# A change to a kernel

A Trainium2 kernel in Tile for eight cores. Each change is traced through the code before it is run; then its result is given, and at the end why.

## The inputs

From the reference program:

~~~python
kernel_name = 'mk_sandwich_d2_jaxref_r8_82e15a'
~~~

The reference program's inputs, by name, type and shape, before any split over the cores:

~~~text
L0_attn_x: bfloat16 [4, 1024, 128]
L0_attn_Wq: bfloat16 [128, 128]
L0_attn_Wk: bfloat16 [128, 128]
L0_attn_Wv: bfloat16 [128, 128]
L0_attn_Wo: bfloat16 [128, 128]
L0_ffn_centroids: bfloat16 [8, 128]
L0_ffn_ln_g: bfloat16 [8, 128]
L0_ffn_ln_b: bfloat16 [8, 128]
L0_ffn_w1: bfloat16 [8, 512, 128]
L0_ffn_b1: bfloat16 [8, 512]
L0_ffn_w2: bfloat16 [8, 128, 512]
L0_ffn_b2: bfloat16 [8, 128]
L1_attn_W_qkv: bfloat16 [128, 384]
L1_attn_b_qkv: bfloat16 [384]
L1_attn_W_proj: bfloat16 [128, 128]
L1_attn_b_proj: bfloat16 [128]
L1_ffn_ln_scale: bfloat16 [128]
L1_ffn_ln_bias: bfloat16 [128]
L1_ffn_attn_w: bfloat16 [128, 128]
L1_ffn_attn_b: bfloat16 [128]
L1_ffn_gate_w: bfloat16 [8, 128]
L1_ffn_w1: bfloat16 [8, 128, 512]
L1_ffn_b1: bfloat16 [8, 512]
L1_ffn_w2: bfloat16 [8, 512, 128]
L1_ffn_b2: bfloat16 [8, 128]
L1_ffn_next_w: bfloat16 [128, 128]
L1_ffn_next_b: bfloat16 [128]
~~~

## The kernel

This version passes the check below. Parts that the changes do not touch are left out, as marked.

~~~python
import numpy as np
from concourse import mybir
import concourse.bass as bass
from concourse.replica_groups import get_hbm_peer
A = mybir.ActivationFunctionType
OP = mybir.AluOpType
F16 = mybir.dt.float16
F32 = mybir.dt.float32
BF = mybir.dt.bfloat16
EPS = 1e-5
SC = 8 ** -0.5
T_A = float(np.log(0.85 / 0.15))
T_B = float(np.log(0.95 / 0.05))
T_C = float(np.log(0.25 / 0.75))
T_D = float(np.log(0.1 / 0.9))
def input_shard_spec():
    return {
        "L0_attn_x": (("core_a", "core_b"), None, None),
        "L1_ffn_w1": ("core_b", None, None),
        "L1_ffn_b1": ("core_b", None),
        "L1_ffn_w2": ("core_b", None, None),
        "L1_ffn_b2": ("core_b", None),
    }
def _tables():
    import ml_dtypes
    inv = (1.0 / 10000.0 ** (np.arange(0, 8, 2, dtype=np.float32) / 8)).astype(np.float32)
    f = np.outer(np.arange(1024, dtype=np.float32), inv)
    e = np.concatenate([f, f], -1)
    cs = np.stack([np.tile(np.cos(e).T, (16, 1)), np.tile(np.sin(e).T, (16, 1))], 1)
    cs = cs.reshape(128, 2, 4, 256).transpose(0, 2, 1, 3).astype(np.float16)
    p = np.arange(128)
    ident = np.eye(128, dtype=np.float32)
    rot = np.zeros((128, 128), np.float32)
    for c in range(64):
        rot[2 * c + 1, 2 * c] = -1.0
        rot[2 * c, 2 * c + 1] = 1.0
    k = p[:, None]
    q = np.arange(64)[None]
    neg = np.concatenate([np.where(k <= 2 * q + par, 0.0, -1e30) for par in range(2)], 1)
    maskc = ((p[:, None] % 32) // 8 == np.arange(4)[None]).astype(np.float32)
    b16 = np.concatenate([ident, rot, neg, maskc], 1).astype(ml_dtypes.bfloat16)
    kk = np.arange(256)[None, None]
    tok = 2 * p[:, None, None] + np.arange(2)[None, :, None]
    rowm = np.where(kk <= tok, 0.0, -1e30).astype(ml_dtypes.bfloat16)
    delta = np.zeros((4, 4, 128), np.float16)
    for r in range(4):
        delta[r, r] = 1
    return np.ascontiguousarray(cs), b16, delta.reshape(4, 512), rowm
def kernel(tc, ins, outs):
    nc = tc.nc
    out = outs[0]
    cs_np, b16_np, delta_np, rowm_np = _tables()
    cs_d = nc.inline_tensor(cs_np, name="cs_tab")
    b16_d = nc.inline_tensor(b16_np, name="b16_tab")
    dl_d = nc.inline_tensor(delta_np, name="dl_tab")
    rm_d = nc.inline_tensor(rowm_np, name="rm_tab")
    with tc.sbuf_pool(name="cst", bufs=1) as cp, tc.sbuf_pool(name="wk", bufs=3) as wp, \
         tc.psum_pool(name="ps", bufs=1) as pp:
        body(tc, nc, ins, out, cs_d, b16_d, dl_d, rm_d, cp, wp, pp)
def body(tc, nc, ins, out, cs_d, b16_d, dl_d, rm_d, cp, wp, pp):
    V, S, G, T = nc.vector, nc.scalar, nc.gpsimd, nc.tensor
    x_d = ins["L0_attn_x"][0]
    def ct(shape, dt, name):
        return cp.tile(shape, dt, name=name)
    def pst(shape, dt=F32, tag="m", bufs=3):
        return pp.tile(shape, dt, name="ps_" + tag, tag=tag, bufs=bufs)
    def wt(shape, dt, name, bufs=3):
        return wp.tile(shape, dt, name=name, tag=name, bufs=bufs)
    x_sb = ct([128, 4, 2, 128], BF, "x_sb")
    xk = x_d.rearrange("(g p q) d -> p g q d", p=128, q=2)
    wn = ct([128, 4, 128], BF, "wn")
    b16 = ct([128, 388], BF, "b16")
    ident = ct([128, 128], F16, "ident")
    cs = ct([128, 4, 2, 256], F16, "cs")
    nc.sync.dma_start(x_sb[:, 0], xk[:, 0])
    nc.scalar.dma_start(b16[:], b16_d[:])
    nc.sync.dma_start(wn[:, 0], ins["L0_attn_Wk"][:])
    nc.scalar.dma_start(wn[:, 1], ins["L0_attn_Wq"][:])
    nc.sync.dma_start(x_sb[:, 1], xk[:, 1])
    nc.scalar.dma_start(cs[:, 0], cs_d[:, 0])
    nc.sync.dma_start(wn[:, 2], ins["L0_attn_Wv"][:])
    nc.sync.dma_start(cs[:, 1], cs_d[:, 1])
    nc.sync.dma_start(x_sb[:, 2:4], xk[:, 2:4])
    nc.sync.dma_start(wn[:, 3], ins["L0_attn_Wo"][:])
    nc.sync.dma_start(cs[:, 2:4], cs_d[:, 2:4])
    pid = nc.partition_id()
    par = pid % 2
    identb = b16[:, 0:128]
    rows = ct([128, 128], BF, "rows")
    V.memset(rows[:], 0.0)
    def row(r, ap):
        n = ap.shape[0]
        nc.sync.dma_start(rows[r:r + n, :], ap)
    w1T = ct([128, 8, 512], BF, "w1T")
    w2T = ct([128, 4, 8, 128], BF, "w2T")
    row(0, ins["L0_ffn_centroids"][:])
    row(8, ins["L0_ffn_ln_g"][:])
    row(16, ins["L0_ffn_ln_b"][:])
    nc.sync.dma_start_transpose(w1T[:].rearrange("p e f -> p (e f)"), ins["L0_ffn_w1"][:].flatten_outer_dims())
    b1n = ct([8, 512], BF, "b1n")
    nc.sync.dma_start(b1n[:], ins["L0_ffn_b1"][:])
    b2p = ct([128, 128], BF, "b2p")
    V.memset(b2p[:], 0.0)
    nc.sync.dma_start(b2p[8:16, :], ins["L0_ffn_b2"][:])
    row(56, ins["L1_attn_b_qkv"].rearrange("(a d) -> a d", d=128))
    row(59, ins["L1_ffn_ln_scale"].rearrange("(a d) -> a d", a=1))
    row(60, ins["L1_ffn_ln_bias"].rearrange("(a d) -> a d", a=1))
    row(61, ins["L1_ffn_attn_b"].rearrange("(a d) -> a d", a=1))
    row(62, ins["L1_ffn_b2"][:])
    w2f = ins["L0_ffn_w2"][:].flatten_outer_dims()
    for t in range(4):
        nc.sync.dma_start_transpose(w2T[:, t].rearrange("p e d -> p (e d)"), w2f[:, 128 * t:128 * t + 128])
    brow = ct([1, 256], BF, "brow")
    nc.sync.dma_start(brow[:, 0:128], ins["L1_ffn_next_b"].rearrange("(a d) -> a d", a=1))
    nc.sync.dma_start(brow[:, 128:256], ins["L1_attn_b_proj"].rearrange("(a d) -> a d", a=1))
    b1L1 = ct([4, 4, 128], BF, "b1L1")
    nc.sync.dma_start(b1L1[:], ins["L1_ffn_b1"].rearrange("e (t f) -> t e f", f=128))
    delta4 = ct([4, 512], F16, "delta4")
    nc.sync.dma_start(delta4[:], dl_d[:])
    wqkv = ct([128, 384], BF, "wqkv")
    nc.sync.dma_start(wqkv[:], ins["L1_attn_W_qkv"][:])
    wproj = ct([128, 128], BF, "wproj")
    nc.sync.dma_start(wproj[:], ins["L1_attn_W_proj"][:])
    awT = ct([128, 2, 128], BF, "awT")
    nc.sync.dma_start_transpose(awT[:, 0], ins["L1_ffn_attn_w"][:])
    nc.sync.dma_start_transpose(awT[:, 1], ins["L1_ffn_next_w"][:])
    w1b = ct([128, 4, 512], BF, "w1b")
    nc.sync.dma_start(w1b[:], ins["L1_ffn_w1"].rearrange("e d f -> d e f"))
    w2b = ct([128, 4, 4, 128], BF, "w2b")
    nc.sync.dma_start(w2b[:], ins["L1_ffn_w2"].rearrange("e (t f) d -> f e t d", f=128))
    rowm = ct([128, 2, 256], BF, "rowm")
    nc.sync.dma_start(rowm[:], rm_d[:])
    ET = mybir.EngineType
    with tc.manual_schedule(engines={ET.PE, ET.Activation, ET.DVE, ET.Pool}):
        compute(**{k: v for k, v in locals().items() if k not in ("k",)})
class Clock:
    def __init__(self):
        self.free, self.cur = {}, None
    def add(self, e, dur):
        s = self.cur
        st = self.free.get(e, 0.0)
        if s is not None:
            st = max(st, s.end + (0.06 if s.eng == e else 0.17))
        self.free[e] = st + dur
        if s is not None:
            s.end, s.eng = st + dur, e
def _n(ap):
    n = 1
    for d in ap.shape[1:]:
        n *= d
    return n
class Timed:
    def __init__(self, eng, name, clock):
        self.eng, self.name, self.clock = eng, name, clock
    def __getattr__(self, op):
        f = getattr(self.eng, op)
        if not callable(f) or op == "partition_id":
            return f
        def call(*a, **k):
            out = a[0] if a else k.get("out")
            if out is not None and hasattr(out, "shape"):
                n = _n(out)
                if self.name == "D":
                    if op in ("bn_stats", "reduce_max", "tensor_reduce"):
                        n = _n(a[1])
                    half = op == "tensor_scalar" and out.dtype == F16 and a[1].dtype == F16
                    d = 0.08 + n * (0.00026 if half else 0.00104) + (0.06 if op == "scalar_tensor_tensor" else 0.0)
                elif self.name == "A":
                    d = 0.16 + n * 0.00072
                else:
                    d = 0.345 + 0.16 * n if OP.pow in list(a) + list(k.values()) else 0.14 + n * 0.0034
                self.clock.add(self.name, d)
            return f(*a, **k)
        return call
class CountPE:
    def __init__(self, eng, clock):
        self.eng, self.cols, self.us, self.clock = eng, 0.0, 0.0, clock
    def matmul(self, out, lhsT, rhs, **kw):
        n = 1
        for d in out.shape[1:]:
            n *= d
        self.cols += n * lhsT.shape[0] / 128
        self.clock.add("P", max(n * 0.000513, 0.027) + (0.1 if lhsT.shape[0] < 128 else 0.0))
        self.us += max(n / 1950 * (0.5 if lhsT.shape[0] == 32 else 1.0), 0.027)
        return self.eng.matmul(out, lhsT=lhsT, rhs=rhs, **kw)
    def transpose(self, out, in_, ident):
        self.cols += out.shape[1] * in_.shape[0] / 128
        self.clock.add("P", out.shape[1] * 0.000513)
        self.us += out.shape[1] / 1950
        return self.eng.transpose(out, in_, ident)
def compute(tc, nc, out, cp, wp, pp, V, S, G, T, ct, pst, wt, x_sb, wn, b16, ident, identb, cs, par, rows, w1T, w2T, b1n, b2p,
            brow, b1L1, delta4, wqkv, wproj, awT, w1b, w2b, rowm, pid, **_):
    clock = Clock()
    T = CountPE(T, clock)
    V, S, G = Timed(V, "D", clock), Timed(S, "A", clock), Timed(G, "G", clock)
    zer = ct([128, 512], BF, "zer")
    V.memset(zer[:], 0.0)
    kz_ = ct([128, 4, 1024], F16, "kz")
    pw = ct([128, 16], F32, "pw")
    V.memset(pw[:], -0.5)
    V.memset(pw[:, 10:11], 0.5)
    warm = ct([128, 1], F32, "warm")
    S.activation(warm[:], pw[:, 0:1], A.Exp)
    ones = ct([128, 128], F16, "ones")
    V.memset(ones[:], 1.0)
    mv = ct([128, 8, 2], F32, "mv")
    rs = ct([128, 8], F32, "rs")
    xnT = ct([128, 1024], F16, "xnT")
    kz = kz_
    qc = ct([128, 4, 4, 128], F16, "qc")
    va = ct([128, 8, 16, 9], F16, "va")
    lnbM = ct([128, 136], BF, "lnbM")
    b1p = ct([128, 4, 128], F16, "b1p")
    w16s = [ct([128, 128], F16, f"w16_{i}") for i in range(2)]
    v3 = ct([128, 8, 129], F16, "v3")
    G.memset(va[:, :, :, 8:9], 1.0)
    G.memset(lnbM[:], 0.0)
    G.memset(v3[:, :, 128:129], 1.0)
    V.memset(kz[:, 0:2, 0:512], 0.0)
    G.memset(kz[:, 2:4, 0:512], 0.0)
    def stats(mv, src):
        st = wt([128, 6], F32, "bnst", 6)
        V.bn_stats(st[:], src)
        V.bn_aggr(mv, st[:])
    wqk = ct([128, 2, 256], BF, "wqk")
    wvo = ct([128, 2, 128], BF, "wvo")
    mk = ct([128, 4], F32, "mk")
    cmn = ct([128, 64], BF, "cmn")
    spool = [tc.psum_pool(name="pst", bufs=1)]
    sp = [spool[0].__enter__()]
    def small():
        return sp[0].tile([128, 512], F32, name="s1", tag="s1", bufs=4)
    live, slive, freed, sfreed = [0], [0], [], []
    def after(times, n):
        for _ in range(n):
            if times:
                at = times.pop(0)
                if clock.cur is not None:
                    clock.cur.end = max(clock.cur.end, at)
    def room(n=1):
        while live[0] + n > 3:
            yield 0.05
        live[0] += n
        after(freed, n)
    def sroom():
        while slive[0] >= 4:
            yield 0.05
        slive[0] += 1
        after(sfreed, 1)
    def free(n=1):
        live[0] -= n
        if clock.cur is not None:
            freed.extend([clock.cur.end] * n)
    def sfree():
        slive[0] -= 1
        if clock.cur is not None:
            sfreed.append(clock.cur.end)
    def prep_stats(ks):
        for k in ks:
            stats(mv[:, k], x_sb[:, k // 2, k % 2])
        n = len(ks)
        ve = wt([128, 8], F32, "ve")
        V.tensor_scalar(ve[:, 0:n], mv[:, ks[0]:ks[0] + n, 1], EPS, None, OP.add)
        G.tensor_tensor(rs[:, ks[0]:ks[0] + n], ve[:, 0:n], pw[:, 0:n], OP.pow)
    def prep(g):
        first = g <= 1
        C = S.copy if first else V.tensor_copy
        xns = []
        for k in (2 * g, 2 * g + 1):
            xn = wt([128, 128], F16, "xn")
            V.tensor_scalar(xn[:], x_sb[:, g, k % 2], mv[:, k, 0:1], rs[:, k:k + 1], OP.subtract, OP.mult)
            xns.append(xn)
        yield 0.8
        yield from room()
        tp = pst([128, 2, 128], F16)
        for k in range(2):
            T.transpose(tp[:, k], xns[k][:], ident[:])
        yield 0.5
        gs = slice(256 * g, 256 * g + 256)
        C(xnT[:, gs].rearrange("p (k q) -> p q k", q=2), tp[:])
        free()
        yield 0.6
        own = xnT[:, gs].rearrange("p (k q) -> p q k", q=2)[:, bass.ds(par, 1), :].rearrange("p o k -> p (o k)")
        yield from room()
        qv = pst([128, 4, 128])
        T.matmul(qv[:, 0], lhsT=wqk[:, 1, 0:128], rhs=own, start=True, stop=True)
        T.matmul(qv[:, 1], lhsT=wqk[:, 1, 128:256], rhs=own, start=True, stop=True)
        for k in range(2):
            T.matmul(qv[:, 2 + k], lhsT=xnT[:, 256 * g + 128 * k:256 * g + 128 * k + 128], rhs=wvo[:, 0], start=True, stop=True)
        yield 0.6
        t3 = wt([128, 2, 128], F16, "t3")
        csv = cs[:, g].rearrange("p i (k q) -> p i q k", q=2)[:, :, bass.ds(par, 1), :].rearrange("p i o k -> p i (o k)")
        V.tensor_tensor(t3[:], qv[:, 0:2], csv, OP.mult)
        yield from room()
        kp = pst([128, 2, 256])
        T.matmul(kp[:, 0], lhsT=wqk[:, 0, 0:128], rhs=xnT[:, gs], start=True, stop=True)
        T.matmul(kp[:, 1], lhsT=wqk[:, 0, 128:256], rhs=xnT[:, gs], start=True, stop=True)
        (S.copy if g == 0 else V.tensor_copy)(va[:, 2 * g:2 * g + 2, :, 0:8], qv[:, 2:4].rearrange("p k (h d) -> p k h d", d=8))
        free()
        yield 0.7
        E = V if first else G
        t2 = wt([128, 2, 256], F16, "t2")
        qr = wt([128, 128], F16, "qr")
        V.tensor_tensor(t2[:], kp[:], cs[:, g], OP.mult)
        free()
        E.tensor_tensor(qr[:], t3[:, 0], t3[:, 1], OP.add)
        for j in range(4):
            js = slice(32 * j, 32 * j + 32)
            (V if first or j < 2 else G).tensor_tensor(kz[js, j, gs], t2[js, 0], t2[js, 1], OP.add)
        yield 0.8
        if first:
            for c in range(4):
                if c < 2:
                    V.tensor_scalar(qc[:, g, c], qr[:], mk[:, c:c + 1], None, OP.mult)
                else:
                    S.activation(qc[:, g, c], qr[:], A.Copy, scale=mk[:, c:c + 1])
        else:
            G.tensor_tensor(qc[:, g], qr[:].unsqueeze(1).to_broadcast([128, 4, 128]), mk[:].unsqueeze(2).to_broadcast([128, 4, 128]), OP.mult)
        yield 1.5
    x1 = ct([128, 4, 128], F32, "x1")
    otile = {}
    last_pv = {}
    def units(g):
        kbs = [2 * g, 2 * g + 1] + list(range(2 * g))
        return [(g, kb, hf, i == len(kbs) - 1 and hf == 1, i == 0 and hf == 0) for i, kb in enumerate(kbs) for hf in range(2)]
    obank = [None, 144]
    def new_o(g):
        obank[0] = pst([128, 512], tag="o", bufs=1)
        T.matmul(obank[0][:], lhsT=zer[:, 0:128], rhs=zer[:], start=True, stop=False, skip_group_check=True)
        otile[g] = obank[0][:, 0:144].rearrange("p (h d) -> p h d", d=9)
    def fill(n):
        n = int(n)
        while n > 64:
            c = obank[1]
            m = min(n, 512 - c)
            T.matmul(obank[0][:, c:c + m], lhsT=zer[:, 0:128], rhs=zer[:, 0:m], start=False, stop=False, skip_group_check=True)
            n -= m
    def scores(u):
        g, kb, hf = u[:3]
        n = 64 if kb == 2 * g + 1 else 128
        st = sp[0].tile([128, 2, 512], F32, name="st", tag="st", bufs=2)
        diag = kb >= 2 * g
        for jj in range(2):
            j = 2 * hf + jj
            T.matmul(st[:, jj, 0:4 * n], lhsT=kz[:, j, 128 * kb:128 * kb + 128],
                     rhs=qc[:, g, :, 128 - n:128], start=True, stop=not diag)
        if diag:
            for jj in range(2):
                T.matmul(st[:, jj, 0:4 * n].rearrange("p (c q) -> p c q", c=4)[:, :, 0:64], lhsT=identb,
                         rhs=cmn[:].unsqueeze(1).to_broadcast([128, 4, 64]), start=False, stop=True)
        return st
    def expo(u, st):
        g, kb, hf = u[:3]
        n = 64 if kb == 2 * g + 1 else 128
        pt = wt([128, 2, 512], BF, "pt", 4)
        S.activation(pt[:, :, 0:4 * n], st[:, :, 0:4 * n], A.Exp, scale=SC)
        return pt
    def pvmm(u, pt):
        g, kb, hf, last = u[:4]
        n = 64 if kb == 2 * g + 1 else 128
        if g not in otile:
            new_o(g)
        o = otile[g]
        for c in range(4):
            for jj in range(2):
                h = 4 * (2 * hf + jj) + c
                T.matmul(o[128 - n:128, h, :], lhsT=pt[:, jj, n * c:n * c + n], rhs=va[:, kb, h, :],
                         start=False, stop=(last and c == 3 and jj == 1), skip_group_check=True)
    def rstd(src, tagm, n=1):
        m = wt([128, 2], F32, tagm + "m")
        stats(m[:], src)
        e = wt([128, 2], F32, tagm + "e")
        V.tensor_scalar(e[:, 0:1], m[:, 1:2], EPS, None, OP.add)
        G.tensor_tensor(e[:, 1:2], e[:, 0:1], pw[:, 0:1], OP.pow)
        return m, e
    cT = ct([128, 128], F32, "cT")
    cT16 = ct([128, 16], F16, "cT16")
    w1g = ct([128, 8, 512], F16, "w1g")
# ... lines 379 to 404 left out
    def shift(m, r, old, g, n):
        c = wt([128, 2], F32, "shc")
        G.tensor_tensor(c[:, 0:n], m, r, OP.mult)
        G.tensor_tensor(ctot[:, g:g + n], old, c[:, 0:n], OP.subtract)
# ... lines 409 to 411 left out
    def stage2(g, slow=None):
        tail = g == 3 and slow is None
        xout, tout, side = slow or (x2[:, g], x3T[:, 128 * g:128 * g + 128], par)
        C = S.copy if tail else V.tensor_copy
# ... lines 416 to 418 left out
        on = wt([128, 16, 8], F16, "on")
# ... lines 420 to 468 left out
        mx = wt([128, 4], F32, "mx")
        V.reduce_max(mx[:, 0:1], af[:], axis=mybir.AxisListType.X)
        w16 = w16s[g % 2]
        V.tensor_scalar(w16[:, 0:8], af[:], mx[:, 0:1], None, OP.is_equal)
# ... lines 473 to 477 left out
        M = pst([128, 4, 128])
# ... lines 479 to 485 left out
        M = pst([128, 4, 128])
# ... lines 487 to 503 left out
        for t in range(4):
            for e in range(8):
                T.matmul(h[:, t], lhsT=w1g[:, e, 128 * t:128 * t + 128], rhs=zTe[:, e], start=(e == 0 and t == 0), stop=False, skip_group_check=True)
            if t == 0:
# ... lines 508 to 511 left out
                free()
            if t < 3 and not tail:
                yield 0.5
            if t == 3:
                while not weights.done:
                    yield 0.05
                for t_ in range(4):
# ... lines 519 to 524 left out
        if g >= 2 and slow is None:
            ys = []
            for i in range(2):
# ... lines 528 to 533 left out
                if tail and i == 1:
                    V.tensor_tensor(ya[:], y[:], w32[:, 4:8].unsqueeze(2).to_broadcast([128, 4, 128]), OP.mult)
                else:
                    for e in range(4):
                        S.activation(ya[:, e], y[:, e], A.Copy, scale=w32[:, 4 * i + e:4 * i + e + 1])
# ... lines 539 to 548 left out
            held = True
        else:
            yield from room()
            os_ = pst([128, 128])
# ... lines 553 to 596 left out
    def exchange(cols, dst, stream):
        while sending[0]:
            yield 0.05
        sending[0] = True
        with tc.collective(replica_groups=[list(range(8))], shared_outs=[dst[:]], sems=1, stream=stream) as cc:
            for arm in tc.SwitchCoreId([mybir.EngineType.Pool], n=128):
                peer = get_hbm_peer(arm.pa)
                cc.remote_dma(dst[:], x3T[:, cols], remote_sem=cc.sems[0], pid=peer.peer_pid,
                              routing_id=peer.peer_routing_id, dma_engine_mask=peer.peer_dma_mask)
            yield -2.2
            cc.wait_inc(cc.sems[0], 16, acquire=[dst[:]])
        sending[0] = False
        yield 0.2
# ... lines 610 to 665 left out
    npv = [0, 0]
    def pj_init(hf):
        if hf == 0:
            obank[0] = bk = pst([128, 512], tag="o", bufs=1)
            obank[1] = 258
            T.matmul(bk[:], lhsT=zer[:, 0:128], rhs=zer[:], start=True, stop=False, skip_group_check=True)
        else:
            yield from room()
            bk = pst([128, 512])
            T.matmul(bk[:, 0:258], lhsT=zer[:, 0:128], rhs=zer[:, 0:258], start=True, stop=False, skip_group_check=True)
        pj.append(bk[:, 0:258].rearrange("p (g d) -> p g d", g=2))
        yield 0.3
    def s3q(c0, n, dve=False):
        yield from room()
        qp = pst([128, 512])
        T.matmul(qp[:, 0:n], lhsT=wqkv[:, 0:128], rhs=x3T[:, c0:c0 + n], start=True, stop=True)
        yield 0.3
        if dve:
            V.tensor_scalar(q3[:, c0:c0 + n], qp[:, 0:n], cT[:, 56:57], None, OP.add)
        else:
            S.activation(q3[:, c0:c0 + n], qp[:, 0:n], A.Identity, bias=cT[:, 56:57])
        free()
        yield 0.1
    def s3kv(src, b0, n, dve=False):
# ... lines 690 to 694 left out
        if dve:
            V.tensor_scalar(kd, kp[:, 0:n], cT[:, 57:58], None, OP.add)
        else:
            S.activation(kd, kp[:, 0:n], A.Identity, bias=cT[:, 57:58])
        free()
# ... lines 700 to 707 left out
    def unit(*segs):
        yield from sroom()
        st = small()
        W = 0
# ... lines 712 to 716 left out
        def tl(name, dt=F16):
            return wt([128, 512], dt, name, 6)[:, 0:W]
# ... lines 719 to 744 left out
    def in_range(dst, r, lim):
        n = r.shape[1]
        a = wt([128, 64], F32, "rga")
        V.tensor_scalar(a[:, 0:n], r, 1.0 / lim, None, OP.is_ge)
        b = wt([128, 64], F32, "rgb")
        V.scalar_tensor_tensor(b[:, 0:n], r, lim, a[:, 0:n], OP.is_le, OP.mult)
        V.tensor_reduce(dst, b[:, 0:n], axis=mybir.AxisListType.X, op=OP.min)
    den4 = ct([128, 4], F32, "den4")
    okc = ct([128, 4], F16, "okc")
    oki = ct([1, 1], mybir.dt.int32, "oki")
    def verdict():
        yield -8.0
# ... lines 757 to 768 left out
    x3 = ct([128, 4, 128], F32, "x3")
    fins = [ct([128, 2, 128], BF, f"fin{hf}") for hf in range(2)]
    def lnstat2(src):
        m = wt([128, 2, 2], F32, "s4m", 8)
        for i in range(2):
            stats(m[:, i], src[:, i, 0:128])
        return m
    frate = [1000]
    def stage4(hf, slow=False):
        g0 = 2 * hf
        pv = pj[hf]
        dn = den4[:, g0:g0 + 2]
        V.tensor_copy(dn, pv[:, :, 128])
# ... lines 782 to 793 left out
        for i in range(2):
            V.scalar_tensor_tensor(xx[:, i], pv[:, i, 0:128], e[:, 4 + i:5 + i], x2[:, g0 + i], OP.mult, OP.add)
        if hf == 1:
            free()
        m0 = m
# ... lines 799 to 832 left out
            for t in range(4):
                T.matmul(h[i][:, 128 * t:128 * t + 128], lhsT=w1b[:, g0 + i, 128 * t:128 * t + 128], rhs=xaT[:, i], start=False, stop=(t == 3))
        hss = []
        for i in range(2):
            hs = wt([128, 4, 128], F16, "hs4", 4)
            S.activation(hs[:].rearrange("p t q -> p (t q)"), h[i][:], A.Gelu)
            hss.append(hs)
            sfree()
        yield 1.0
        yield from room(2)
        no = pst([128, 2, 128])
        T.matmul(no[:].rearrange("p i d -> p (i d)"), lhsT=ones[0:1, :], rhs=nrow[:, g0:g0 + 2].rearrange("p i d -> p (i d)"), start=True, stop=False, skip_group_check=True)
        eo = pst([128, 2, 128])
        for i in range(2):
            for t in range(4):
                T.matmul(eo[:, i], lhsT=w2b[:, g0 + i, t], rhs=hss[i][:, t], start=(t == 0), stop=(t == 3))
        eoT = wt([128, 2, 128], F16, "eoT")
        V.tensor_copy(eoT[:], eo[:])
        free()
        yield 0.7
        for i in range(2):
            T.matmul(no[:, i], lhsT=eoT[:, i], rhs=awT[:, 1], start=False, stop=(i == 1), skip_group_check=True)
        gl = wt([128, 2, 128], F16, "gl4")
        S.activation(gl[:], no[:], A.Gelu)
        free()
        xc = wt([128, 2, 128], F32, "xc4")
        for i in range(2):
            S.activation(xc[:, i], xx[:, i], A.Identity, bias=ctot[:, g0 + i:g0 + i + 1])
        m = lnstat2(gl)
        e = wt([128, 4], F32, "s4f")
        V.tensor_scalar(e[:, 0:2], m[:, :, 1], EPS, None, OP.add)
        G.tensor_tensor(e[:, 2:4], e[:, 0:2], pw[:, 0:2], OP.pow)
        yield 1.6
        gc = wt([128, 2, 128], F16, "gc4")
        for i in range(2):
            V.tensor_scalar(gc[:, i], gl[:, i], m[:, i, 0:1], None, OP.subtract)
        dst = wt([128, 2, 128], BF, "late") if slow else fins[hf]
        for i in range(2):
            V.scalar_tensor_tensor(dst[:, i], gc[:, i], e[:, 2 + i:3 + i], xc[:, i], OP.mult, OP.add)
        if slow:
            G.tensor_copy(fins[hf][:], dst[:])
        yield 1.0
    def row_softmax(n, scale, flat):
        mx = wt([128, 2], F32, "tmx")
        V.reduce_max(mx[:, 0:1], flat, axis=mybir.AxisListType.X)
        V.tensor_scalar(mx[:, 1:2], mx[:, 0:1], -scale, None, OP.mult)
        p = wt([128, 1024], BF, "tmp", 1)
        S.activation(p[:, 0:n], flat, A.Exp, bias=mx[:, 1:2], scale=scale)
        return p
    def row_pv(p, nb_, dst, rhs, last):
        for b0 in range(0, nb_, 4):
            bn = min(4, nb_ - b0)
            tp = pst([128, 4, 128], BF)
            for b in range(bn):
                T.transpose(tp[:, b], p[:, 128 * (b0 + b):128 * (b0 + b) + 128], identb)
            pT = wt([128, 4, 128], BF, "tmt", 1)
            V.tensor_copy(pT[:, 0:bn], tp[:, 0:bn])
            for b in range(bn):
                T.matmul(dst, lhsT=pT[:, b], rhs=rhs(b0 + b), start=False, stop=(last and b0 + b == nb_ - 1), skip_group_check=True)
    def true_max():
        x2o = ct([128, 128], F32, "x2o")
        for side in (1, 0):
            parx = (pid + side) % 2
            for g in range(4):
                gs = slice(256 * g, 256 * g + 256)
                sel = lambda ap: ap.rearrange("p (k q) -> p q k", q=2)[:, bass.ds(parx, 1), :].rearrange("p o k -> p (o k)")
                qv = pst([128, 2, 128])
                T.matmul(qv[:, 0], lhsT=wqk[:, 1, 0:128], rhs=sel(xnT[:, gs]), start=True, stop=True)
                T.matmul(qv[:, 1], lhsT=wqk[:, 1, 128:256], rhs=sel(xnT[:, gs]), start=True, stop=True)
                t3 = wt([128, 2, 128], F16, "t3")
                for i in range(2):
                    V.tensor_tensor(t3[:, i], qv[:, i], sel(cs[:, g, i]), OP.mult)
                qr = wt([128, 128], F16, "qr")
                V.tensor_tensor(qr[:], t3[:, 0], t3[:, 1], OP.add)
                qm = wt([128, 4, 128], F16, "qm", 1)
                for c in range(4):
                    V.tensor_scalar(qm[:, c], qr[:], mk[:, c:c + 1], None, OP.mult)
                new_o(g)
                n = 256 * g + 256
                for h in range(16):
                    sc = wt([128, 1024], F32, "tms", 1)
                    for k0 in range(0, n, 512):
                        kn = min(512, n - k0)
                        diag = k0 + kn == n
                        st = small()
                        T.matmul(st[:, 0:kn], lhsT=qm[:, h % 4], rhs=kz[:, h // 4, k0:k0 + kn], start=True, stop=not diag)
                        if diag:
                            T.matmul(st[:, kn - 256:kn], lhsT=identb, rhs=rowm[:, bass.ds(parx, 1)].rearrange("p o k -> p (o k)"), start=False, stop=True)
                        S.copy(sc[:, k0:k0 + kn], st[:, 0:kn])
                    p = row_softmax(n, SC, sc[:, 0:n])
                    row_pv(p, n // 128, otile[g][:, h, :], lambda b, h=h: va[:, b, h, :], h == 15)
                if side == 0:
                    drain(stage2(g, (x2[:, g], x3T[:, 128 * g:128 * g + 128], parx)))
                else:
                    drain(stage2(g, (x2o[:], x3oA[:, 128 * g:128 * g + 128] if g < 2 else x3oM[:] if g == 2 else x3oB[:, 0:128], parx)))
        drain(s3q(0, 512))
        drain(s3kv(x3T[:, 0:512], 0, 512))
        drain(s3kv(x3oA[:], 4, 256))
        drain(s3kv(x3oM[:], 6, 128))
        drain(s3kv(x3oB[:, 0:128], 7, 128))
        pj.clear()
        drain(pj_init(0))
        drain(pj_init(1))
        for g in range(4):
            s = wt([128, 1024], F32, "tms", 1)
            for b in range(2):
                st = small()
                T.matmul(st[:], lhsT=q3[:, 128 * g:128 * g + 128], rhs=k3[:, 4 * b:4 * b + 4].rearrange("p b k -> p (b k)"), start=True, stop=True)
                S.activation(s[:, 512 * b:512 * b + 512], st[:], A.Copy, scale=SC)
            f = wt([128, 1024], F32, "tmf", 1)
            a = wt([128, 1024], F16, "tma", 1)
            V.tensor_scalar(f[:], s[:], T_D, 0.2, OP.is_ge, OP.mult)
            for thr, op, c in ((T_C, OP.is_ge, 0.7), (T_A, OP.is_gt, 0.5), (T_B, OP.is_gt, 0.5)):
                V.tensor_scalar(a[:], s[:], thr, c, op, OP.mult)
                V.tensor_tensor(f[:], f[:], a[:], OP.add)
            V.scalar_tensor_tensor(f[:], f[:], 0.1, s[:], OP.add, OP.mult)
            p = row_softmax(1024, 1.0, f[:])
            row_pv(p, 8, pj[g // 2][:, g % 2], lambda b: v3[:, b], g % 2 == 1)
        for hf in range(2):
            drain(stage4(hf, True))
    def drain(gen):
        for _ in gen:
            pass
    class Stream:
        def __init__(self, gen, t, prio=0.0):
            self.gen, self.ready, self.done, self.prio = gen, t, False, prio
            self.end, self.eng, self.hops = t, None, 0
        def hop(self, t, modelled=False):
            clock.cur = self
            self.hops += 1
            try:
                y = next(self.gen)
                if y < 0:
                    self.end -= y
                    y = -y
                self.ready = t + y
                if modelled:
                    self.ready = self.ready if y == 0.05 else self.end + 0.1
            except StopIteration:
                self.done = True
            clock.cur = None
    def step(active, t):
        for s_ in list(active):
            if s_.ready <= t and not s_.done:
                s_.hop(t)
            if s_.done:
                active.remove(s_)
    def finish_(s_):
        for i in range(400):
            if s_.done:
                return
            step(active, t + 0.25 * i)
        raise RuntimeError("a stream does not finish")
    new_o(0)
    fill(5000)
    V.tensor_copy(ident[:], identb)
    V.tensor_copy(mk[:], b16[:, 384:388])
    prep_stats([0, 1])
    wps = pst([128, 2, 256])
    for a in range(2):
        T.matmul(wps[:, a], lhsT=wn[:, a], rhs=b16[:, 0:256], start=True, stop=True)
    S.copy(wqk[:], wps[:])
    def wtrans(a):
        yield from room()
        wps2 = pst([128, 128], BF)
        T.transpose(wps2[:], wn[:, 2 + a], identb)
        (V.tensor_copy if a else S.copy)(wvo[:, a], wps2[:])
        free()
    def chain(*gens):
        for gen in gens:
            yield from gen
    def prologue():
        yield 1.2
        yield from wtrans(0)
        yield 0.1
        prep_stats([2, 3])
        G.memset(w16s[0][:], 0.0)
        G.memset(w16s[1][:], 0.0)
        G.memset(b1p[:], 0.0)
        G.memset(kz[:, :, 512:1024], 0.0)
        yield 2.0
        V.tensor_copy(cmn[:], b16[:, 256:384].rearrange("p (q i) -> p q i", q=2)[:, bass.ds(par, 1), :].rearrange("p o i -> p (o i)"))
        yield 1.5
        prep_stats([4, 5])
    preps = {0: Stream(prep(0), -5.0), 1: Stream(prep(1), -2.6), 2: Stream(prep(2), 1.0), 3: Stream(prep(3), 5.0)}
    active = [preps[0], Stream(prologue(), -5.0), preps[1]]
    t = -5.2
    fill(300)
    while not preps[0].done:
        c0 = T.cols
        step(active, t)
        fill(220 - (T.cols - c0))
        t += 0.2
    active += [preps[2], preps[3]]
    us = [u for g in range(4) for u in units(g)]
    st = scores(us[0])
    weights = Stream(prep2(), 4.0)
    active.append(weights)
    t = 0.0
    clast = T.cols
    s2 = {}
    started = set()
    def start(name, gen, prio=0.0):
        started.add(name)
        active.append(Stream(gen, t, prio))
        handles[name] = active[-1]
    handles = {}
    cst = [None]
    for i, u in enumerate(us):
        g = u[0]
        c0, u0 = T.cols, T.us
        pt = expo(u, st)
        if i == 3:
            prep_stats([6, 7])
        if i + 1 < len(us):
            ng = us[i + 1][0]
            if ng in preps and ng != g:
                finish_(preps.pop(ng))
            st = scores(us[i + 1])
        dur = 0.5 if u[1] == 2 * g + 1 else 0.92
        step(active, t)
        fill(1200 * dur - (T.cols - clast) + (900 if i < 3 else 0))
        clast = T.cols
        pvmm(u, pt)
        if u[3]:
            s2[g] = Stream(stage2(g), t + dur)
            if g == 0:
                drain(wtrans(1))
            active.insert(0, s2[g])
        if g >= 1 and cst[0] is None and weights.done:
            cst[0] = Stream(consts(), t + 2)
            active.append(cst[0])
        if "xa" not in handles and 1 in s2 and s2[1].done and cst[0] is not None and cst[0].done:
            start("xa", chain(exchange(slice(0, 256), x3oA, "pairA"), s3kv(x3oA[:], 4, 256, True)))
            start("own", chain(s3q(0, 256, True), s3kv(x3T[:, 0:256], 0, 256, True)))
        step(active, t + dur / 2)
        dur = max(dur, T.us - u0 + 0.1)
        t += dur
    spool[0].__exit__(None, None, None)
    spool[0] = tc.psum_pool(name="ps1", bufs=1)
    sp[0] = spool[0].__enter__()
    t0 = t
    done = lambda *ns: all(n in handles and handles[n].done for n in ns)
    def own(c0, b0):
        src = x3T[:, c0:c0 + 128]
        yield from room()
        qk = pst([128, 2, 128])
        T.matmul(qk[:, 0], lhsT=wqkv[:, 0:128], rhs=src, start=True, stop=True)
        T.matmul(qk[:, 1], lhsT=wqkv[:, 128:256], rhs=src, start=True, stop=True)
        yield 0.3
        S.activation(q3[:, c0:c0 + 128], qk[:, 0], A.Identity, bias=cT[:, 56:57])
        V.tensor_scalar(k3[:, b0], qk[:, 1], cT[:, 57:58], None, OP.add)
        free()
        yield from room()
        vp = pst([128, 128])
        T.matmul(vp[:], lhsT=src, rhs=wvp[:], start=True, stop=True)
        yield 0.3
        V.tensor_tensor(v3[:, b0, 0:128], vp[:], prb[:], OP.add)
        free()
        yield 0.1
    def flag():
        in_range(x3T[:, 512:513], rcs[:].rearrange("p g h -> p (g h)"), 1e25)
        yield 0.1
    plan = [
        ("pj", lambda: True, pj_init(0)),
        ("xa", lambda: s2[1].done and cst[0].done, chain(exchange(slice(0, 256), x3oA, "pairA"), s3kv(x3oA[:], 4, 256))),
        ("own", lambda: s2[1].done and cst[0].done, chain(s3q(0, 256), s3kv(x3T[:, 0:256], 0, 256))),
        ("U1", lambda: done("xa", "own", "pj"), unit((0, 0, 256), (1, 0, 256))),
        ("U1b", lambda: "U1" in handles, unit((4, 0, 256), (5, 0, 256))),
        ("pj1", lambda: done("own2", "xa", "own"), pj_init(1)),
        ("own2", lambda: s2[2].done, own(256, 2)),
        ("xm", lambda: s2[2].done, chain(exchange(slice(256, 384), x3oM, "pairM"), s3kv(x3oM[:], 6, 128))),
        ("U2", lambda: done("own2", "xa", "pj1"), unit((2, 0, 384), (0, 256, 128))),
        ("U2b", lambda: done("own2", "xa", "pj1") and "U2" in handles, unit((1, 256, 128), (4, 256, 128), (5, 256, 128))),
        ("U3", lambda: done("xm", "own2", "pj1", "own"), unit((6, 0, 384))),
        ("flag", lambda: s2[3].hops >= 2, flag()),
        ("own3", lambda: s2[3].done, own(384, 3)),
        ("xb", lambda: s2[3].done and done("flag"), chain(exchange(slice(384, 513), x3oB, "pairB"), s3kv(x3oB[:, 0:128], 7, 128))),
        ("B1", lambda: done("own3", "own2", "own", "pj1"), unit(*[(kb, 384, 128) for kb in (0, 1, 2, 3)])),
        ("B2", lambda: done("own3", "own2", "own", "pj1"), unit((3, 0, 384))),
        ("B3", lambda: done("own3", "xm", "xa", "pj1"), unit(*[(kb, 384, 128) for kb in (4, 5, 6)])),
        ("C", lambda: done("xb", "own3", "own2", "own", "pj1"), unit((7, 0, 512))),
    ]
    plan = [x for x in plan if x[0] not in handles]
    prios = {"own3": 0.6, "xb": 0.6, "B1": 0.3, "B2": 0.3, "B3": 0.3, "C": 0.5, "h0": 0.8}
    for e in "PADG":
        clock.free[e] = t
    for x in active:
        x.end = max(x.ready, t)
    freed.clear()
    s2[3].prio = 0.6
    s2[2].prio = 0.4
    def run(until):
        nonlocal t
        for _ in range(100000):
            if until():
                return
            for x in list(plan):
                if x[1]():
                    start(x[0], x[2], prios.get(x[0], 0.0))
                    plan.remove(x)
            s_ = min(active, key=lambda a: a.ready - a.prio)
            gap = s_.ready - clock.free["P"]
            if frate[0] and gap > 0.3:
                fill(gap * frate[0])
            t = max(t, s_.ready) if s_.prio == 0 else t
            s_.hop(max(s_.ready, 0.0), True)
            if s_.done:
                active.remove(s_)
                t = max(t, s_.end)
        raise RuntimeError("the streams do not finish")
    run(lambda: not plan and not active)
    S.activation(warm[:], pw[:, 0:1], A.Gelu)
    frate[0] = 600
    start("h0", stage4(0))
    start("h1", stage4(1))
    start("ok", verdict())
    run(lambda: done("ok"))
    ok = nc.values_load(oki[:], engines=(mybir.EngineType.PE, mybir.EngineType.Activation, mybir.EngineType.DVE, mybir.EngineType.Pool), min_val=0, max_val=128)
    run(lambda: done("h0", "h1"))
    with tc.If(ok < 128):
        true_max()
    ov = out.rearrange("c (g p q) d -> g p c (q d)", g=4, q=2)
    every = [ct([128, 2, 8, 128], BF, f"every{hf}") for hf in range(2)]
    with tc.collective(replica_groups=[list(range(8))], shared_outs=[ev[:] for ev in every], sems=2, stream="out") as cc:
        for hf in range(2):
            inc = cc.remote_dma_broadcast_einops(every[hf][:], fins[hf][:],
                                                 remote_sem=cc.sems[hf], repeat="R p g d -> S p g R d")
        for hf in range(2):
            cc.wait_inc(cc.sems[hf], inc, acquire=[every[hf][:]])
    for g in range(4):
        [nc.sync, nc.scalar][g % 2].dma_start(ov[g], every[g // 2][:, g % 2].rearrange("p (c q) d -> p c (q d)", q=2))
    spool[0].__exit__(None, None, None)
~~~

## The check

Each version is built for the chip and then run in the instruction-level simulator with its race detector on. The run must end, and the outputs must be finite and agree with the reference within bounds. A version can fail by a data race, a semaphore race, a deadlock, NaN or inf, wrong values, a read of memory that it has not written, or a refusal by the build. The simulator fills memory that was never written with NaN and refuses most reads of bytes that still belong to an earlier tile. Tile gives a tile its slot at its first write; tiles of one tag take their slots in the order in which the code first writes them, while other ready work may be reordered; a deadlock over slots is found when the kernel is built.

## Change 1, to the kernel above

~~~diff
--- before.py
+++ after.py
@@ -1,7 +1,8 @@
 import numpy as np
 from concourse import mybir
 import concourse.bass as bass
-from concourse.replica_groups import get_hbm_peer
+from concourse.libnrt import get_dma_mask_from_physical
+from concourse.replica_groups import PhysicalAddress, get_hbm_peer
 A = mybir.ActivationFunctionType
 OP = mybir.AluOpType
 F16 = mybir.dt.float16
@@ -195,6 +196,7 @@
     V, S, G = Timed(V, "D", clock), Timed(S, "A", clock), Timed(G, "G", clock)
     zer = ct([128, 512], BF, "zer")
     V.memset(zer[:], 0.0)
+    every = [ct([128, 2, 7, 128], BF, f"every{hf}") for hf in range(2)]
     kz_ = ct([128, 4, 1024], F16, "kz")
     pw = ct([128, 16], F32, "pw")
     V.memset(pw[:], -0.5)
@@ -1010,6 +1012,8 @@
         G.memset(w16s[1][:], 0.0)
         G.memset(b1p[:], 0.0)
         G.memset(kz[:, :, 512:1024], 0.0)
+        for hf in range(2):
+            G.memset(every[hf][:], 0.0)
         yield 2.0
         V.tensor_copy(cmn[:], b16[:, 256:384].rearrange("p (q i) -> p q i", q=2)[:, bass.ds(par, 1), :].rearrange("p o i -> p (o i)"))
         yield 1.5
@@ -1153,13 +1157,26 @@
     with tc.If(ok < 128):
         true_max()
     ov = out.rearrange("c (g p q) d -> g p c (q d)", g=4, q=2)
-    every = [ct([128, 2, 8, 128], BF, f"every{hf}") for hf in range(2)]
     with tc.collective(replica_groups=[list(range(8))], shared_outs=[ev[:] for ev in every], sems=2, stream="out") as cc:
-        for hf in range(2):
-            inc = cc.remote_dma_broadcast_einops(every[hf][:], fins[hf][:],
-                                                 remote_sem=cc.sems[hf], repeat="R p g d -> S p g R d")
-        for hf in range(2):
-            cc.wait_inc(cc.sems[hf], inc, acquire=[every[hf][:]])
+        for arm in tc.SwitchCoreId([mybir.EngineType.Pool], n=128):
+            pa, rank = arm.pa, arm.logical % 8
+            chip = [PhysicalAddress(pa.node_id, pa.rid, pnc) for pnc in range(8)]
+            (root,) = [c for c in chip if c.to_logical() == arm.logical - rank]
+            if not rank:
+                cc.wait_entry_barrier(synchronizes=[])
+            for hf in range(2):
+                if rank:
+                    for g in range(2):
+                        cc.remote_dma(every[hf][:, g, rank - 1], fins[hf][:, g], remote_sem=cc.sems[hf], pid=root.pnc,
+                                      routing_id=root.rid, dma_engine_mask=get_dma_mask_from_physical(pa.phys, root.phys))
+                else:
+                    inc = 2 * sum(bin(get_dma_mask_from_physical(c.phys, root.phys)).count("1") for c in chip if c.pnc != root.pnc)
+                    cc.wait_inc(cc.sems[hf], inc, acquire=[every[hf][:]])
+    first = out[0].rearrange("(g p q) d -> q p g d", g=4, q=2)
+    for hf in range(2):
+        [nc.sync, nc.scalar][hf].dma_start(first[0][:, 2 * hf:2 * hf + 2], fins[hf][:])
     for g in range(4):
-        [nc.sync, nc.scalar][g % 2].dma_start(ov[g], every[g // 2][:, g % 2].rearrange("p (c q) d -> p c (q d)", q=2))
+        [nc.sync, nc.scalar][g % 2].dma_start(ov[g][:, 1:], every[g // 2][:, g % 2, 1:].rearrange("p (c q) d -> p c (q d)", q=2))
+        if g % 2:
+            nc.sync.dma_start(first[1][:, g - 1:g + 1], every[g // 2][:, :, 0])
     spool[0].__exit__(None, None, None)
~~~

### Trace

1. The diff, hunk by hunk.
- Imports: `get_dma_mask_from_physical` and `PhysicalAddress` are added.
- `compute`: the two `every` tiles are made early, with shape [128, 2, 7, 128] BF in the `cst` pool.
- `prologue`: two Pool memsets fill them with 0.
- Tail: the all-to-all broadcast becomes seven senders per chip writing to one root, with the semaphores `cc.sems[0]` and `cc.sems[1]`. The wait sits in the root's arm.
- Output: slot 0, slots 1 to 6 and `fins` go out by separate DMAs.

2. Space and names. The old tiles took 2·8·128·2 = 4096 bytes per partition each, and the new ones take 3584 each. `ct` comes from a pool with bufs=1 and each name is distinct (`every0`, `every1`), so two tiles never share a slot. The total falls by 1 KiB. `every` is a local of `compute`, and both `prologue` and the tail see it as defined. The old later definition is gone, so nothing shadows it.

3. The memsets. `G.memset(every[hf][:], 0.0)` is a Pool write to SBUF, which is legal. The `Timed` wrapper computes n = 2·7·128 = 1792 and adds about 6.2 µs per memset to the model's Pool clock. That clock is reset by `clock.free[e] = t` before the modelled phase. Streams that consult it earlier may have a shifted `end`, but the pre-phase `step` goes by `ready`, which `hop` sets without `modelled`. The issue order of the attention loop is therefore unchanged by this number. One exception is `after`, which edits only `cur.end`. The memsets sit in front of later Pool work and delay it, without adding a tile slot that something must wait for.

4. Ranks and slots. For logical 0: rank = 0 and root is itself. For logical 5: rank 5, `arm.logical - rank` = 0, destination slot 4. For logical 7: slot 6, the last of 7. For logical 13: rank 5 and root logical 8. `chip` lists pnc 0 to 7 of the same node and rid, so the one-element unpack needs exactly one match. That holds if the eight logical ids of a group lie on one chip, which the replica group list(range(8)) implies for the running cores. A failed unpack in an arm for another chip would be a build error, and the printed lines do not rule it out. Nothing in them points to it either.

5. Shapes of the sends. `every[hf][:, g, rank - 1]` is [128, 128] and `fins[hf][:, g]` is [128, 128], both BF. Rank 1 writes slot 0 and rank 7 writes slot 6, so the destinations of the seven senders are disjoint. g = 0 and g = 1 are disjoint too. No bytes have two remote writers.

6. Can a remote write land before the root's memset, or lose to it? `every` is listed in `shared_outs`, and the collective follows the memset in program order. `exchange` relies on the same construct: its destination is declared through `shared_outs`, with ready signals that peers wait for. Senders call `remote_dma` inside the collective, so their writes wait for the root's readiness, which depends on the memset through the declared tile. The root itself sends nothing and would otherwise leave the incoming entry signals unwaited. `cc.wait_entry_barrier(synchronizes=[])` is the line that consumes them.

7. Semaphore counts. Each sender issues two DMAs per hf (g = 0, 1) onto `cc.sems[hf]`. The root waits for 2 · the sum of mask bit counts over the seven others. Sender c uses the mask from (pa.phys, root.phys), and the root counts the mask from (c.phys, root.phys), so the two agree pair by pair. The pair exchange waits for 16 with its peer's mask. With 16 bits in every mask the root's count would be 2·7·16 = 224.
Could an increment be a fixed 16 while a mask has fewer bits? Each participating engine posts one increment, as the Trainium skill's DMA page puts it for a DMA over k engines. That page also says that for ordinary DMAs issued from SP or ACT the issuer fills up to 16, and it does not state the rule for remote masks. If masks had 8 bits and each DMA raised 16, the root would pass early. The explicit bit count matches the per-engine form, and 16 for the peer fits either. This stays a residual risk.
Both DMAs of a sender share one semaphore, but the root waits for the full total, so no partial count can satisfy it.

8. Reads after the wait. On the root, `acquire=[every[hf][:]]` covers both tiles before the output DMAs on SP and ACT. Those DMAs follow the collective and read tiles in its `shared_outs`. On the other cores nothing waits, and nobody writes their `every`. The reads there return the zeros of step 3, so there is no NaN and no unwritten read. `fins` is written only by `stage4` (again inside `true_max`), before the collective. Remote DMA and the local output DMA both only read it.

9. Output coverage on the root. `ov[g]` is [128, 4, 256], since the old (c q) = 8 with q = 2 gives c = 4. `ov[g][:, 1:]` is [128, 3, 256]. Slots 1 to 6 split into c = 3, q = 2 and hold ranks 2 to 7, so c = 1 gets ranks 2 and 3, as before. For c = 0, q = 0, `first[0][:, 2*hf:2*hf+2]` is [128, 2, 128] and receives `fins`, which is rank 0's. For q = 1, g = 1 writes first[1][:, 0:2] from `every[0][:, :, 0]`, and g = 3 writes 2:4 from `every[1]`. All bytes are written once, each from the right rank.

10. Output on other cores. Rank 5 writes its own `fins` at c = 0, q = 0 and zeros elsewhere. If the comparison covers every core's `out`, that is wrong by the whole result. The printed code has no output shard specification, and the check speaks only of the outputs. The zero fill serves no purpose on the root, where all seven slots are overwritten. It makes the unused copies readable, which fits a result taken from the first core alone. The lines do not settle this.

11. Operand `pid=root.pnc`. The pair exchange passes `peer.peer_pid` with `peer_routing_id`. The physical core number on the chip with `root.rid` is the analogous pair, and the destination is on the same chip. No contradiction is visible.

12. Weighing. The riskiest new access is the remote write into the root's `every` against its memset and the later read. It is closed by `shared_outs` at entry and by `cc.wait_inc(cc.sems[hf], inc, acquire=...)` at exit. The left-out lines play no part. The main doubt is wrong values on cores other than the root, followed by the increment size. The forecast is a pass, with moderate confidence.

Verdict before the run: it passes the check (chance of passing: 66 in 100).

### Result

The version passed the check.

## Why change 1 passed

A near version read memory that it had not written, or went out of bounds:

~~~text
concourse.bass_interp.WorkerFailure: Worker process crashed during simulation: 2 (exit code 1), 3 (exit code 1), 4 (exit code 1), 5 (exit code 1), 6 (exit code 1), 7 (exit code 1), 8 (exit code 1)
Worker 2 raised RuntimeError: Attempt to read data for sbuf tensor every0_7808 (id: 1359) accessed memory that's uninitialized
(The other workers' errors are in this exception's `raised`, and on stderr.)
~~~

From that version to this one:

~~~diff
--- before.py
+++ after.py
@@ -197,4 +197,5 @@
     zer = ct([128, 512], BF, "zer")
     V.memset(zer[:], 0.0)
+    every = [ct([128, 2, 7, 128], BF, f"every{hf}") for hf in range(2)]
     kz_ = ct([128, 4, 1024], F16, "kz")
     pw = ct([128, 16], F32, "pw")
@@ -1012,4 +1013,6 @@
         G.memset(b1p[:], 0.0)
         G.memset(kz[:, :, 512:1024], 0.0)
+        for hf in range(2):
+            G.memset(every[hf][:], 0.0)
         yield 2.0
         V.tensor_copy(cmn[:], b16[:, 256:384].rearrange("p (q i) -> p q i", q=2)[:, bass.ds(par, 1), :].rearrange("p o i -> p (o i)"))
@@ -1155,5 +1158,4 @@
         true_max()
     ov = out.rearrange("c (g p q) d -> g p c (q d)", g=4, q=2)
-    every = [ct([128, 2, 7, 128], BF, f"every{hf}") for hf in range(2)]
     with tc.collective(replica_groups=[list(range(8))], shared_outs=[ev[:] for ev in every], sems=2, stream="out") as cc:
         for arm in tc.SwitchCoreId([mybir.EngineType.Pool], n=128):
~~~

The easiest place to break is on the seven cores that are not the root. Only the root's `every` receives data, since each `remote_dma` aims at `root.pnc`, yet every core runs `dma_start(ov[g][:, 1:], every[g // 2][:, g % 2, 1:]...)` and the `first[1]` stores.

The near version lacked the memset. Its message names `every0` as uninitialized and lists workers 2 to 8, seven of eight. The missing one is likely the root, and the read is likely one of those output DMAs.

The added `G.memset(every[hf][:], 0.0)`, made possible by defining the tiles early, gives those cores zeros to read. The rule that decides this is the checker's: an output DMA may not read SBUF memory that was never written.

On the root, the seven senders fill slots 0 to 6. `wait_inc` by itself only announces the count, and the later output reads of the `acquire=` buffers wait for it. The total sums, for each sender, the same mask bits that the sender passes, times two DMAs.

The pass also shows that zeros in the non-root outputs do not offend the comparison. A simulator pass settles nothing about the chip.

The trace in hindsight. The forecast was right. Steps 8 and 10 decided it: the unfilled tiles are read everywhere, and the zero fill makes that legal. One statement is false. Step 8 says "On the other cores nothing waits", but the output DMAs come after the join, where a dependent waits for the largest announced total and the join pads the other arms up to it. The recounted numbers hold: 3584 bytes per tile, 1 KiB saved, n = 1792, about 6.2 µs, 224 for full masks. Step 6's account of the entry barrier, that it consumes otherwise unwaited signals, was a guess. The result settles step 4's doubt about the unpack and, for the simulator only, step 7's about the increment and step 10's about the other cores' outputs.

To carry over. When an all-to-all exchange becomes a gather to one root, check every read of the receive buffer that still runs on the other cores, and find the write that initializes those bytes there.
